# A change to a kernel

A Trainium2 kernel in raw Bass. Each change is traced through the code before it is run; then its result is given, and at the end why.

## The inputs

From the reference program:

~~~python
kernel_name = 'mk_flamingo_gated_d1_seqx_r8_9b323c'
~~~

The reference program's inputs, by name, type and shape:

~~~text
x: float32 [32, 64, 128]
ctx_1024: float32 [32, 64, 128]
mask_BxS2_bk0: bool [32, 64]
g_xattn: float32 [1]
g_ffn: float32 [1]
L0_xattn_g1: float32 [128]
L0_xattn_b1: float32 [128]
L0_xattn_g2: float32 [128]
L0_xattn_b2: float32 [128]
L0_xattn_Wq: float32 [128, 1024]
L0_xattn_Wkv: float32 [128, 2048]
L0_xattn_Wout: float32 [1024, 128]
L0_ffn_gate_w: float32 [8, 128]
L0_ffn_wi_gate: float32 [8, 512, 128]
L0_ffn_wi_up: float32 [8, 512, 128]
L0_ffn_wo: float32 [8, 128, 512]
~~~

## The kernel

This version passes the check below. Parts that the changes do not touch are left out, as marked.

~~~python
from contextlib import ExitStack
import concourse.bass as bass
from concourse import mybir
F32 = mybir.dt.float32
F32R = mybir.dt.float32r
BF16 = mybir.dt.bfloat16
U32 = mybir.dt.uint32
I32 = mybir.dt.int32
U8 = mybir.dt.uint8
ALU = mybir.AluOpType
ACT = mybir.ActivationFunctionType
AX_X = mybir.AxisListType.X
P = 128
B, S, D = 32, 64, 128
HEADS, DH = 16, 64
EPS = 1e-5
E, F = 8, 512
TOP_K = 2
N = B * S
CAP = max(int(N / E * 1.25), 1)
ROWS = TOP_K * CAP
SLOTS = E * ROWS
# ... lines 23 to 28 left out
GT = GB * S
# ... lines 30 to 32 left out
FC = F // P
SC = ROWS // P
NT = N // P
HEADS_OF_SLOT = {2: (0, 3), 3: (3, 6), 4: (6, 9), 5: (9, 12), 6: (12, 14), 7: (14, 16)}
assert ROWS % P == 0 and CAP <= 512 and NG % 2 == 0
def flamingo_block(nc, x, ctx_in, mask, g_xattn, g_ffn, g1, b1, g2, b2, Wq, Wkv, Wout,
                   gate_w, wi_gate, wi_up, wo, out):
    with ExitStack() as ctx:
        def sb(name, shape, dt=F32, scope=ctx):
            return scope.enter_context(nc.sbuf_tensor(name, shape, dt))
# ... lines 43 to 51 left out
        ident = sb("ident", [P, P])
        before = sb("before", [P, P], BF16)
        ones = sb("ones", [P, P], BF16)
        iota_i = sb("iota_i", [P, E], I32)
        iota_e = sb("iota_e", [P, E])
# ... lines 57 to 59 left out
        row_offset = sb("row_offset", [P, SC])
# ... lines 61 to 63 left out
        gate_t = sb("gate_t", [P, E])
# ... lines 65 to 67 left out
        A = sb("A", [P, 2, HEADS, D], F32R)
# ... lines 69 to 71 left out
        XT = sb("XT", [P, 2, 2, GB, P], F32R)
# ... lines 73 to 91 left out
        logits = sb("logits", [P, TC, E])
# ... lines 93 to 95 left out
        onehot = sb("onehot", [P, TC * TOP_K, E], BF16)
        counts = sb("counts", [P, TOP_K * E], BF16)
        placed = sb("placed", [P, TC * TOP_K, E])
# ... lines 99 to 110 left out
        row_i = sb("row_i", [P, 2, SC], U32)
        with ExitStack() as first:
            wq_sb = sb("wq_sb", [P, HEADS * DH], F32, first)
            wkv_sb = sb("wkv_sb", [P, 2 * HEADS * DH], F32, first)
            wout_sb = sb("wout_sb", [P, HEADS // 2, D], F32, first)
            gate_sb = sb("gate_sb", [E, D], F32, first)
            w_t = sb("w_t", [P, 3 * HEADS // 2, P], F32, first)
            empty = sb("empty", [P, SC, ROW], F32, first)
# ... lines 119 to 121 left out
        with ExitStack() as third:
            hid = sb("hid", [P, TOP_K, 2, FC, CAP], F32R, third)
            hid_full = sb("hid_full", [P, 4, CAP], F32, third)
            yet = sb("yet", [P, ROWS], F32, third)
            ye = sb("ye", [P, 2, SC, D], F32, third)
            silu = sb("silu", [P, 2, CAP], F32, third)
            xe_t = sb("xe_t", [P, 2, 2, SC * P], F32R, third)
            xe = sb("xe", [P, 2, SC, ROW], F32, third)
            ewt = sb("ewt", [P, 2, 3, 2, FC, P], F32R, third)
            ew = sb("ew", [P, 2, 3, FC, P], F32, third)
# ... lines 132 to 137 left out
        tr_bank = bank("tr")
        px_bank = bank("pxb")
        q_bank = [bank("q0"), bank("q1")]
        y_bank = bank("yb")
        r_bank = bank("rb")
        setup_banks = [sc_bank[0], sc_bank[1], tr_bank, px_bank, q_bank[0], q_bank[1]]
# ... lines 144 to 155 left out
        xt_done, xt_hi, xt_lo = sem("xt_done"), sem("xt_hi"), sem("xt_lo")
        q_done, q_hi, q_lo = sem("q_done"), sem("q_hi"), sem("q_lo")
        mask_ready = sem("mask_ready")
        s_done, max_done, exp_done = sem("s_done"), sem("max_done"), sem("exp_done")
# ... lines 160 to 168 left out
        slot_done = sem("slot_done")
# ... lines 170 to 172 left out
        in_xe = [sem("in_xe0"), sem("in_xe1")]
        turned, turned_hi, turned_lo, rows_done = sem("turned"), sem("turned_hi"), sem("turned_lo"), sem("rows_done")
        gu_done, silu_done, hid_done = sem("gu_done"), sem("silu_done"), sem("hid_done")
        hid_hi, hid_lo = sem("hid_hi"), [sem("hid_lo_first"), sem("hid_lo_second")]
        yet_done, yet_copied, ye_done, ye_copied, ye_free, y_sent = sem("yet_done"), sem("yet_copied"), sem("ye_done"), sem("ye_copied"), sem("ye_free"), sem("y_sent")
        waits_met = sem("waits_met")
        picked = [sem(f"picked{r}") for r in range(4)]
        part_done, final_done, stored = sem("part_done"), sem("final_done"), sem("stored")
        def apart(eng):
            eng.sem_inc(waits_met, 1)
        def schedule(eng, body):
            body(0, 0, False, False, True, True)
            body(1, 1, True, False, True, True)
            with eng.Fori(1, NG // 2 - 1) as it:
                body(it * 2, 0, True, True, True, True)
                body(it * 2 + 1, 1, True, True, True, True)
            body(NG - 2, 0, True, True, False, True)
            body(NG - 1, 1, True, True, False, False)
        def experts(eng, body):
            body(0, 0, 1)
            body(1, 1, 2)
            with eng.Fori(1, E // 2 - 1) as it:
                body(it * 2, 0, it + 1)
                body(it * 2 + 1, 1, it + 2)
# ... lines 197 to 203 stand in the diff
            return ap.rearrange(f"p {' '.join(names)} -> p ({' '.join(names)})")
        def turned_into(part, p, j):
            if j < 3:
                return flat(ewt[:, p, j, part])
            return xe_t[:, p, part, 0:512] if j == 3 else xe_t[:, p, part, 512:ROWS]
# ... lines 209 to 215 stand in the diff
        def _(sp):
            def load_tok(n, p):
                sp.dma_start(tok[0:S, p], ctx_in[n * GB:(n + 1) * GB].rearrange("b s d -> s b d")).then_inc(in_tok[p], 16)
                sp.dma_start(tok[S:P, p], x[n * GB:(n + 1) * GB].rearrange("b s d -> s b d")).then_inc(in_tok[p], 16)
                sp.dma_start(mask_u8[:, p], mask[n * GB:(n + 1) * GB].rearrange("b s -> (b s)").unsqueeze(0)
                             ).then_inc(in_tok[p], 16)
            def load_resid(n, p):
                sp.dma_start(x1[:, p], x_flat[n * GT:(n + 1) * GT, :].rearrange("(c p) d -> p c d", p=P)
                             ).then_inc(in_resid[p], 16)
            sp.dma_start(wq_sb[:], Wq).then_inc(in_qkv, 16)
            load_tok(0, 0)
            sp.dma_start(wkv_sb[:], Wkv).then_inc(in_qkv, 16)
            sp.dma_start(wout_sb[:], Wout.rearrange("(c p) e -> p c e", p=P)).then_inc(in_wout, 16)
            load_tok(1, 1)
            load_resid(0, 0)
            load_resid(1, 1)
            sp.wait_ge(empty_ready, 2)
            for e in range(E):
                sp.dma_start(x_slots[e * ROWS:(e + 1) * ROWS, :].rearrange("(c p) d -> p c d", p=P),
                             empty[:]).then_inc(slots_empty, 16)
            for c in range(TOP_K * NT // 4):
                sp.dma_start(y_tokens[c * 512:(c + 1) * 512, :].rearrange("(c p) d -> p c d", p=P),
                             empty[:, 0:4, 0:D]).then_inc(slots_empty, 16)
            for n in range(2, 5):
# ... lines 240 to 260 left out
            def load_expert(e, p):
# ... lines 262 to 264 left out
                sp.dma_start(ew[:, p, 2], wo[bass.ds(e, 1)].rearrange("o d (c f) -> d (o c) f", c=FC)
# ... lines 266 to 281 left out
            def next_expert(e, p):
                sp.wait_ge(turned, e * TURNS + TURNS)
# ... lines 284 to 286 left out
            with sp.Fori(0, E // 2 - 1) as it:
                next_expert(it * 2, 0)
                next_expert(it * 2 + 1, 1)
            sp.wait_ge(y_sent, 16 * SC * E)
# ... lines 291 to 301 left out
        def _(pool):
# ... lines 303 to 309 left out
            const(pool.memset(ident[:], 0.0))
            const(pool.memset(before[:], 0.0))
            pool.wait_ge(const_step, 2)
            const(pool.affine_select(out=ident[:], in_=ident[:], compare_op=ALU.not_equal, fill=1.0, base=0,
# ... lines 314 to 323 left out
            const(pool.iota(iota_i[:], [[1, E]], base=0, channel_multiplier=0))
            const(pool.iota(token_i[:], [[P, NT]], base=0, channel_multiplier=1))
            for k in range(TC * TOP_K):
                const(pool.memset(k_offset[:, k:k + 1], float(k % TOP_K * CAP)))
# ... lines 328 to 334 left out
            const(pool.affine_select(out=row_offset[:], in_=row_offset[:], compare_op=ALU.is_gt, fill=float(N),
                                     base=CAP, pattern=[[-P, SC]], channel_multiplier=-1))
# ... lines 337 to 348 left out
            def ln_gain(n, p):
                pool.wait_ge(normed_done, n + 1)
                pool.tensor_tensor(tok[:, p], tok[:, p], affine[:, 0:1, :].broadcast_to((P, GB, D)),
                                   ALU.mult).then_inc(scaled_done, 1)
# ... lines 353 to 361 left out
            ln_gain(0, 0)
            ln_shift(0, 0)
            ln_rstd(1)
            ln_gain(1, 1)
# ... lines 366 to 384 left out
                pool.tensor_copy(xn[:, p, :, D], token_f[:, bass.ds(n * TC, TC)]).then_inc(xn_done, 1)
            def count_tokens(n):
                pool.wait_ge(pos_done, n + 1)
                for c in range(TC):
                    pool.tensor_tensor(counts[:], counts[:], onehot[:, TOP_K * c:TOP_K * (c + 1), :].rearrange(
                        "p k e -> p (k e)"), ALU.add).then_inc(counts_step, 1)
                    pool.wait_ge(counts_step, n * TC + c + 2)
                pool.wait_ge(wts_done, n + 1)
                apart(pool)
                pool.tensor_copy(wts_all[:, bass.ds(n * TC, TC), :], wts_g[:]).then_inc(wts_kept, 1)
            def scatter(n, p, k):
                if k == 0:
                    pool.wait_ge(slot_done, n + 1)
                    apart(pool)
                for c in range(TC):
                    i = TOP_K * c + k
                    pool.indirect_dma_start(x_slots, bass.IndirectOffsetOnAxis(slot[:, p, i:i + 1], 0),
                                            xn[:, p, c], None, bounds_check=SLOTS - 1, oob_is_err=False
                                            ).then_inc(scattered[p], 16)
            pool.wait_ge(slots_empty, 16 * (E + TOP_K * NT // 4))
            def group(g, p, y, tail, ln, more):
                for i in range(HALVES):
                    normalise(g * HALVES + i, i)
# ... lines 408 to 420 stand in the diff
                    if tail and i == 6:
                        scatter(g - 2, p, 0)
                    if tail and i == 7:
                        scatter(g - 2, p, 1)
            schedule(pool, group)
            for n in (NG - 2, NG - 1):
                token_rstd(n)
                number_tokens(n, n % 2)
                count_tokens(n)
                scatter(n, n % 2, 0)
                scatter(n, n % 2, 1)
            def hidden_rest(e, f):
                pool.wait_ge(hid_hi, e * UNITS + f + 1)
                pool.tensor_tensor(hid[:, 0, 1, f], hid_full[:, f], hid[:, 0, 0, f].bitcast(F32),
                                   ALU.subtract).then_inc(hid_lo[0], 1)
            def send_rows(e, p, c):
                pool.indirect_dma_start(y_tokens, bass.IndirectOffsetOnAxis(row_i[:, p, c:c + 1], 0),
                                        ye[:, p, c], None, bounds_check=TOP_K * N - 1, oob_is_err=False
                                        ).then_inc(y_sent, 16)
            def rows_copied(e):
                pool.wait_ge(rows_done, e + 1)
                pool.wait_ge(ye_copied, e * 2 + 2)
                apart(pool)
            def expert(e, p, number):
                first = isinstance(e, int) and e == 0
                if not first:
                    if not (isinstance(e, int) and e == 1):
                        pool.wait_ge(y_sent, (e - 1) * 16 * SC)
                    pool.sem_inc(ye_free, 1)
                for f in range(FC):
                    hidden_rest(e, f)
                if not first:
                    rows_copied(e - 1)
                    for c in range(SC):
                        send_rows(e - 1, 1 - p, c)
            experts(pool, expert)
            pool.wait_ge(y_sent, (E - 1) * 16 * SC)
            rows_copied(E - 1)
            for c in range(SC):
                send_rows(E - 1, 1, c)
        @block.scalar
        def _(act):
# ... lines 463 to 467 left out
            for k in range(6):
                act.wait_ge(wt_done, k + 1)
                act.copy(flat(w_t[:, 4 * k:4 * k + 4]), setup_banks[k][:]).then_inc(wt_copied, 1)
            def xt_round(n, p, src):
                act.wait_ge(xt_done, n + 1)
                act.copy(flat(XT[:, p, 0]), src[:]).then_inc(xt_hi, 1)
            def X_round(n, p):
                if not (isinstance(n, int) and n < 2):
                    act.wait_ge(px_done, (n - 1) * HALVES)
                act.wait_ge(tok_done, n + 1)
                act.copy(X[:, p, 0], tok[:, p]).then_inc(X_hi, 1)
            X_round(0, 0)
            xt_round(0, 0, r_bank)
            def ab_round(k):
                act.wait_ge(ab_done, k + 1)
                h0 = 8 * (k % 4 // 2) + k % 2
                dst = (A if k < 4 else Bw)[:, 0, h0:h0 + 7:2]
                act.activation(dst, setup_banks[k % 6][:].rearrange("p (h d) -> p h d", h=4), ACT.Copy,
# ... lines 486 to 488 left out
            xt_round(1, 1, y_bank)
            def q_round(n, p, k):
                act.wait_ge(q_done, n * 8 + k + 1)
                act.copy(q[:, p, 0, :, 2 * k:2 * k + 2, :].rearrange("p b h s -> p h b s"),
# ... lines 493 to 501 left out
                    act.activation(probs[:, r, j], sc_bank[r][:, j * P:(j + 1) * P], ACT.Exp,
                                   bias=neg_max[:, r, j:j + 1], accum_out=sums[:, r, j:j + 1]
                                   ).then_inc(exp_done, 1)
            def probs_round(v, i, early):
                act.wait_ge(tr_done, v + 1)
                if not early:
                    act.wait_ge(px_done, v - 1)
                act.copy(probs_t[:, i % 2, 0], tr_bank[:]).then_inc(tr_hi, 1)
            def px_round(v, p, i):
                b, hf = divmod(i, 2)
                act.wait_ge(px_done, v + 1)
                act.copy(flat(px[:, p, 0, b, 8 * hf:8 * hf + 8]), px_bank[:]).then_inc(px_hi, 1)
            def copy_y(n):
                act.wait_ge(y_done, n + 1)
                act.copy(flat(yt[:]), y_bank[:, 0:GT]).then_inc(y_copied, 1)
            def copy_xnt(n):
                act.wait_ge(xnt_done, n + 1)
                act.copy(flat(xn_t[:]), r_bank[:, 0:GT]).then_inc(xnt_copied, 1)
            def gate_ratio(n):
                act.wait_ge(gap_done, n + 1)
                act.activation(ratio[:], gap[:], ACT.Exp).then_inc(ratio_done, 1)
            act.wait_ge(slots_empty, 16 * (E + TOP_K * NT // 4))
            def group(g, p, y, tail, ln, more):
                start = isinstance(g, int) and g == 0
                for i in range(HALVES):
                    u = g * HALVES + i
# ... lines 528 to 534 stand in the diff
                    if not (start and i < 1):
                        probs_round(u - 1, (i - 1) % 2, start and i < 3)
                    if tail and i == 2:
                        copy_xnt(g - 2)
                    if tail and i == 4:
# ... lines 540 to 546 stand in the diff
            probs_round(LAST - 1, 1, False)
            px_round(LAST - 1, 1, HALVES - 1)
            def turn_round(e, p, j):
                act.wait_ge(turned, e * TURNS + j + 1)
                dst = turned_into(0, p, j)
                act.copy(dst, turn_bank(e, j)[:, 0:dst.shape[1]]).then_inc(turned_hi, 1)
            copy_xnt(NG - 2)
            gate_ratio(NG - 2)
            copy_y(NG - 1)
            for j in range(3):
                turn_round(0, 0, j)
            copy_xnt(NG - 1)
            gate_ratio(NG - 1)
            turn_round(0, 0, 3)
            turn_round(0, 0, 4)
            def hid_round(e, u):
                k, f = divmod(u, FC)
                act.wait_ge(hid_done, e * UNITS + u + 1)
# ... lines 565 to 571 stand in the diff
                    act.wait_ge(gu_done, e * UNITS + u + 1)
                    act.activation(silu[:, u % 2], sc_bank[u % 2][:, 0:CAP], ACT.Silu).then_inc(silu_done, 1)
                    if not (first and u == 0):
                        if u == 0:
# ... lines 576 to 582 stand in the diff
                    if number is not None and u in TURN_AFTER:
                        turn_round(e + 1, 1 - p, TURN_AFTER[u])
            experts(act, expert)
            hid_round(E - 1, UNITS - 1)
            copy_yet(E - 1, 1)
        @block.tensor
        def _(pe):
            def product(o, w, v, n, start=True, stop=True, **kw):
                for t, (a, b) in enumerate(((0, 0), (0, 1), (1, 0))):
                    mm = pe.matmul(o, w(a), v(b), start=start and t == 0, stop=stop and t == 2, **kw)
                return mm
            pe.wait_ge(consts, 1)
            pe.wait_ge(in_qkv, 32)
            for k in range(6):
                for j in range(4):
                    c = 4 * k + j
                    src = wq_sb[:, c * P:(c + 1) * P] if c < 8 else wkv_sb[:, (c - 8) * P:(c - 7) * P]
                    mm = pe.transpose(setup_banks[k][:, j * P:(j + 1) * P], src, ident[:])
                mm.then_inc(wt_done, 1)
            def transpose_tok(n, p, dst):
                pe.wait_ge(tok_done, n + 1)
                for b in range(GB):
                    mm = pe.transpose(dst[:, b * P:(b + 1) * P], tok[:, p, b], ident[:])
                mm.then_inc(xt_done, 1)
            transpose_tok(0, 0, r_bank)
            pe.wait_ge(in_small, 48)
            pe.transpose(y_bank[:, 0:E], gate_sb[:], ident[0:E, 0:E]).then_inc(gate_done, 1)
            pe.wait_ge(in_wout, 16)
            pe.wait_ge(wt_copied, 6)
            for k in range(8):
                if k >= 6:
                    pe.wait_ge(ab_lo, k - 5)
                for j in range(4):
                    h = 8 * (k % 4 // 2) + 2 * j + k % 2
                    rows = slice(DH * (h % 2), DH * (h % 2) + DH)
                    if k < 4:
                        lhs, rhs = w_t[rows, h // 2], w_t[rows, 8 + h // 2]
                    else:
                        lhs, rhs = w_t[rows, 16 + h // 2], wout_sb[rows, h // 2]
                    mm = pe.matmul(setup_banks[k % 6][:, j * P:(j + 1) * P], lhs, rhs, start=True, stop=True)
                mm.then_inc(ab_done, 1)
            def project(n, p, k, fresh=False):
                if not fresh:
                    pe.wait_ge(q_lo, n * 8 + k - 1)
                for h in (2 * k, 2 * k + 1):
                    mm = product(q_bank[k % 2][:, (h % 2) * GT:(h % 2 + 1) * GT], lambda a: A[:, a, h],
                                 lambda b: XT[:, p, b, :, S:P], GT)
                mm.then_inc(q_done, 1)
            pe.wait_ge(gate_copied, 1)
            transpose_tok(1, 1, y_bank)
            pe.wait_ge(ab_lo, 8)
            pe.wait_ge(xt_lo, 1)
            for k in range(8):
                project(0, 0, k, fresh=k < 2)
# ... lines 637 to 644 stand in the diff
                pe.matmul(s[:, :, 0:S], ones[0:1, :], mask_g[:, p, b:b + 1].broadcast_to((1, PAIRS, S)),
                          start=True, stop=False, skip_group_check=True)
                for j in range(PAIRS):
                    h = 2 * (PAIRS * hf + j)
                    mm = product(s[:, j], lambda a: flat(q[:, p, a, b, h:h + 2]), lambda c: XT[:, p, c, b], P,
                                 start=False, stop=j == PAIRS - 1, skip_group_check=True)
                mm.then_inc(s_done, 1)
            def transpose_probs(v, i, early):
                pe.wait_ge(norm_done, v + 1)
                if not early:
                    pe.wait_ge(tr_lo, v)
                for j in range(PAIRS):
                    mm = pe.transpose(tr_bank[:, j * P:(j + 1) * P], probs[:, i % 2, j], ident[:])
                mm.then_inc(tr_done, 1)
            def mix(v, p, i, early):
                pe.wait_ge(tr_lo, v + 1)
                if i == 0:
                    pe.wait_ge(X_lo, 1 if early else mix_group[0] + 1)
                if not early:
                    pe.wait_ge(px_lo, v)
                product(px_bank[:], lambda a: X[:, p, a, i // 2], lambda b: probs_t[:, i % 2, b], 512
                        ).then_inc(px_done, 1)
            mix_group = [0]
            def out_heads(n, p, h0, h1):
# ... lines 669 to 671 left out
                for h in range(h0, h1):
                    mm = product(y_bank[:, 0:GT], lambda a: Bw[:, a, h], lambda b: px[:, p, b, :, h], GT,
                                 start=h == 0, stop=h == HEADS - 1)
                if h1 == HEADS:
                    mm.then_inc(y_done, 1)
            def transpose_y(n):
                pe.wait_ge(y_copied, n + 2)
                for c in range(TC):
                    mm = pe.transpose(r_bank[:, c * P:(c + 1) * P], yt[:, c], ident[:])
                mm.then_inc(yt_done, 1)
            def transpose_xn(n, p):
                pe.wait_ge(xn_done, n * (TC + 1) + TC + 1)
                for c in range(TC):
                    mm = pe.transpose(r_bank[:, c * P:(c + 1) * P], xn[:, p, c, 0:D], ident[:])
                mm.then_inc(xnt_done, 1)
            def route_logits(n):
                pe.wait_ge(xnt_copied, n + 1)
                for c in range(TC):
                    mm = pe.matmul(r_bank[:, c * E:(c + 1) * E], xn_t[:, c], gate_t[:], start=True, stop=True)
                mm.then_inc(logits_done, 1)
            def positions(n):
                pe.wait_ge(onehot_done, n + 1)
                pe.wait_ge(counts_step, n * TC + 1)
                for c in range(TC):
                    o = r_bank[:, 64 + c * TOP_K * E:64 + (c + 1) * TOP_K * E]
                    hot = [flat(onehot[:, TOP_K * a:TOP_K * (a + 1)]) for a in range(c + 1)]
                    pe.matmul(o, before[:], hot[c], start=True, stop=False)
                    for a in range(c):
                        pe.matmul(o, ones[:], hot[a], start=False, stop=False)
                    mm = pe.matmul(o, ones[:], counts[:], start=False, stop=True)
                mm.then_inc(pos_done, 1)
            def group(g, p, y, tail, ln, more):
                start = isinstance(g, int) and g == 0
                for i in range(HALVES):
                    u = g * HALVES + i
                    mix_group[0] = g
                    scores(g, p, u, i, start and i < 2)
                    if more:
                        if i == 0:
                            pe.wait_ge(xt_lo, g + 2)
                        project(g + 1, 1 - p, i)
                    if tail and i == 0:
                        if isinstance(g, int) and g == NG - 1:
                            pass
                        transpose_y(g - 2)
                    if tail and i == 2:
                        transpose_xn(g - 2, p)
                    if tail and i == 3:
                        route_logits(g - 2)
                    if tail and i == 5:
# ... lines 722 to 728 stand in the diff
                    if not (start and i < 2):
                        mix(u - 2, p if i >= 2 else 1 - p, (i - 2) % HALVES, start and i == 2)
                    if not (start and i < 1):
                        transpose_probs(u - 1, i - 1, start and i == 1)
            schedule(pe, group)
            transpose_y(NG - 2)
            mix(LAST - 2, 1, HALVES - 2, False)
            transpose_probs(LAST - 1, 1, False)
            transpose_xn(NG - 2, 0)
            mix(LAST - 1, 1, HALVES - 1, False)
            route_logits(NG - 2)
            out_heads(NG - 1, 1, 0, HEADS)
# ... lines 741 to 747 stand in the diff
                    pe.wait_ge(in_xe[p], number * 16)
                chunks = (ew[:, p, j, c] for c in range(FC)) if j < 3 else (
                    xe[:, p, c, 0:D] for c in range((j - 3) * 4, min(SC, (j - 2) * 4)))
                for c, chunk in enumerate(chunks):
                    mm = pe.transpose(turn_bank(e, j)[:, c * P:(c + 1) * P], chunk, ident[:])
                mm.then_inc(turned, 1)
            turn(0, 0, 0, 1)
            pe.wait_ge(slot_done, NG - 1)
            transpose_y(NG - 1)
            turn(0, 0, 1, 1)
            transpose_xn(NG - 1, 1)
            turn(0, 0, 2, 1)
            route_logits(NG - 1)
            positions(NG - 1)
            pe.wait_ge(slot_done, NG)
            turn(0, 0, 3, 1)
            turn(0, 0, 4, 1)
            def gate_up(e, p, u):
                k, f = divmod(u, FC)
                if not (isinstance(e, int) and e == 0 and u < 2):
                    pe.wait_ge(hid_done, e * UNITS + u - 1)
                for j, b in enumerate((sc_bank[u % 2], q_bank[u % 2])):
# ... lines 770 to 812 stand in the diff
                dve.wait_ge(in_tok[p], loads * 48)
                for b in range(GB):
                    dve.bn_stats(stats[:, b], tok[:, p, b]).then_inc(stats_step, 1)
                dve.wait_ge(stats_step, n * 2 * GB + GB)
                if not isinstance(n, int):
                    apart(dve)
                for b in range(GB):
                    dve.bn_aggr(moments[:, b], stats[:, b]).then_inc(stats_step, 1)
            def ln_normalise(n, p):
                dve.wait_ge(rstd_step, n * 2 + 2)
                for b in range(GB):
                    ins = dve.tensor_scalar(tok[:, p, b], tok[:, p, b], moments[:, b, 0:1], rstd[:, b:b + 1],
                                            ALU.subtract, ALU.mult)
                ins.then_inc(normed_done, 1)
            def rest(out_lo, full, hi, wait_for, value, done, scale=None):
                dve.wait_ge(wait_for, value)
                if scale is None:
                    dve.tensor_tensor(out_lo, full, hi.bitcast(F32), ALU.subtract).then_inc(done, 1)
                else:
                    dve.scalar_tensor_tensor(out_lo, full, scale, hi.bitcast(F32), ALU.mult, ALU.subtract
                                             ).then_inc(done, 1)
            def xt_rest(n, p, src):
                rest(flat(XT[:, p, 1]), src[:], flat(XT[:, p, 0]), xt_hi, n + 1, xt_lo)
# ... lines 836 to 844 left out
            dve.tensor_copy(gate_t[:], y_bank[:, 0:E]).then_inc(gate_copied, 1)
            xt_rest(0, 0, r_bank)
            for k in range(8):
                dst = A if k < 4 else Bw
                h0 = 8 * (k % 4 // 2) + k % 2
                rest(dst[:, 1, h0:h0 + 7:2], setup_banks[k % 6][:].rearrange("p (h d) -> p h d", h=4),
                     dst[:, 0, h0:h0 + 7:2], ab_hi, k + 1, ab_lo, SCALE if k < 4 else None)
            xt_rest(1, 1, y_bank)
            def q_rest(n, p, k):
# ... lines 854 to 859 left out
                ins.then_inc(q_lo, 1)
# ... lines 861 to 871 left out
            def px_rest(v, p, i):
                b, hf = divmod(i, 2)
                rest(flat(px[:, p, 1, b, 8 * hf:8 * hf + 8]), px_bank[:], flat(px[:, p, 0, b, 8 * hf:8 * hf + 8]),
                     px_hi, v + 1, px_lo)
            def probs_rest(v, i):
                rest(probs_t[:, i % 2, 1], tr_bank[:], probs_t[:, i % 2, 0], tr_hi, v + 1, tr_lo)
            def residual(n, p, nh):
                dve.wait_ge(yt_done, n + 1)
                dve.wait_ge(in_resid[p], nh * 16 + 16)
                dve.scalar_tensor_tensor(flat(x1[:, p]), r_bank[:, 0:GT], tanhs[:, 0:1], flat(x1[:, p]),
# ... lines 882 to 896 left out
            def route(n):
# ... lines 898 to 904 left out
                step(dve.tensor_copy(flat(logits[:]), r_bank[:, 0:TC * E]))
# ... lines 906 to 911 left out
                dve.tensor_tensor(onehot[:], iota_e[:].unsqueeze(1).broadcast_to((P, TC * TOP_K, E)),
                                  choice[:].unsqueeze(2).broadcast_to((P, TC * TOP_K, E)), ALU.is_equal
# ... lines 914 to 916 left out
            def place(n, p):
# ... lines 918 to 922 left out
                    dve.wait_ge(place_step, n * PLACE + done[0])
                dve.wait_ge(ratio_done, n + 1)
                dve.wait_ge(pos_done, n + 1)
                step(dve.tensor_tensor(placed[:], r_bank[:, 64:64 + TC * TOP_K * E].rearrange(
                         "p (c e) -> p c e", e=E), onehot[:], ALU.mult),
                     dve.tensor_scalar(ratio1[:], ratio[:], 1.0, None, ALU.add),
                     dve.scalar_tensor_tensor(base[:], choice[:], float(ROWS), k_offset[:], ALU.mult, ALU.add))
                step(dve.tensor_reduce(pos[:], placed[:], AX_X, ALU.add),
                     dve.reciprocal(wts[:, :, 0], ratio1[:]))
                step(dve.tensor_tensor(base_k[:], base[:], pos[:], ALU.add),
                     dve.tensor_scalar(valid[:], pos[:], float(CAP), None, ALU.is_lt),
                     dve.tensor_tensor(wts[:, :, 1], ratio[:], wts[:, :, 0], ALU.mult))
                step(dve.scalar_tensor_tensor(moved[:], base_k[:], float(-SLOTS), valid[:], ALU.add, ALU.mult))
                dve.tensor_scalar(slot[:, p], moved[:], float(SLOTS), None, ALU.add).then_inc(slot_done, 1)
                dve.wait_ge(wts_kept, n + 1)
                dve.tensor_scalar(wts_g[:], wts[:], tanhs[:, 1:2], None, ALU.mult).then_inc(wts_done, 1)
                assert done[0] == PLACE
            dve.wait_ge(tanh_done, 1)
            dve.wait_ge(consts, 1)
            half = [None]
            def group(g, p, y, tail, ln, more):
                start = isinstance(g, int) and g == 0
                gh = g // 2 if isinstance(g, int) else half[0]
                for i in range(HALVES):
                    u = g * HALVES + i
                    row_recip(u, i)
                    if more:
                        q_rest(g + 1, 1 - p, i)
                    if not (start and i < 2):
                        px_rest(u - 2, p if i >= 2 else 1 - p, (i - 2) % HALVES)
                    if not (not more and i == 7):
                        row_max(u + 1, i + 1, start and i < 1)
                    if not (start and i < 1):
                        probs_rest(u - 1, i - 1)
                    if tail and i == 0:
# ... lines 958 to 974 stand in the diff
            group(1, 1, True, False, True, True)
            with dve.Fori(1, NG // 2 - 1) as it:
                half[0] = it
                group(it * 2, 0, True, True, True, True)
                group(it * 2 + 1, 1, True, True, True, True)
            group(NG - 2, 0, True, True, False, True)
            group(NG - 1, 1, True, True, False, False)
            residual(NG - 2, 0, NG // 2 - 1)
            px_rest(LAST - 2, 1, HALVES - 2)
            probs_rest(LAST - 1, 1)
            token_norm(NG - 2, 0)
            px_rest(LAST - 1, 1, HALVES - 1)
            route(NG - 2)
            place(NG - 2, 0)
            def turn_rest(e, p, j):
                dst, hi = turned_into(1, p, j), turned_into(0, p, j)
                rest(dst, turn_bank(e, j)[:, 0:dst.shape[1]], hi, turned_hi, e * TURNS + j + 1, turned_lo)
            turn_rest(0, 0, 0)
            residual(NG - 1, 1, NG // 2 - 1)
            turn_rest(0, 0, 1)
            token_norm(NG - 1, 1)
            turn_rest(0, 0, 2)
            route(NG - 1)
            place(NG - 1, 1)
            turn_rest(0, 0, 3)
# ... lines 1000 to 1010 stand in the diff
                    dve.wait_ge(silu_done, e * UNITS + u + 1)
                    if u >= FC:
                        dve.wait_ge(hid_lo[0], e * FC + u - FC + 1)
                    dve.tensor_tensor(hid_full[:, u % 4], silu[:, u % 2], q_bank[u % 2][:, 0:CAP], ALU.mult
                                      ).then_inc(hid_done, 1)
                    if u == 0 and not first:
# ... lines 1017 to 1026 stand in the diff
                    dve.wait_ge(ye_free, e)
                dve.tensor_tensor(row_i[:, p], xe[:, p, :, D], row_offset[:], ALU.add).then_inc(rows_done, 1)
# ... lines 1029 to 1035 stand in the diff
                dve.wait_ge(picked[r], 16 * TOP_K)
                for c in range(4 * r, 4 * r + 4):
                    dve.scalar_tensor_tensor(part[:, c], y_pick[:, 0, c], wts_all[:, c, 0:1], x1_all[:, c],
                                             ALU.mult, ALU.add).then_inc(part_done, 1)
                dve.wait_ge(part_done, 4 * r + 4)
                for c in range(4 * r, 4 * r + 4):
                    dve.scalar_tensor_tensor(final[:, c], y_pick[:, 1, c], wts_all[:, c, 1:2], part[:, c],
                                             ALU.mult, ALU.add).then_inc(final_done, 1)
_INS = ['x', 'ctx_1024', 'mask_BxS2_bk0', 'g_xattn', 'g_ffn', 'L0_xattn_g1', 'L0_xattn_b1', 'L0_xattn_g2',
        'L0_xattn_b2', 'L0_xattn_Wq', 'L0_xattn_Wkv', 'L0_xattn_Wout', 'L0_ffn_gate_w', 'L0_ffn_wi_gate',
        'L0_ffn_wi_up', 'L0_ffn_wo']
_OUT = ((32, 64, 128), 'float32')
def kernel(**inputs):
    import numpy as _np
    import concourse.bacc as _bacc
    from concourse import mybir as _mybir
    from concourse.bass_utils import run_bass_kernel_spmd as _run
    nc = _bacc.Bacc("TRN2", target_bir_lowering=False, num_devices=1)
    arrays, args = {}, []
    for name in _INS:
        a = _np.ascontiguousarray(inputs[name])
        arrays[f"in_{name}_dram"] = a
        args.append(nc.dram_tensor(f"in_{name}_dram", a.shape, _mybir.dt.from_np(a.dtype), kind="ExternalInput").ap())
    out = nc.dram_tensor("out_0_dram", _OUT[0], _mybir.dt.from_np(_np.dtype(_OUT[1])), kind="ExternalOutput").ap()
# ... lines 1060 to 1062 left out
~~~

## The check

Each version is built for the chip and then run in the instruction-level simulator with its race detector on. The run must end, and the outputs must be finite and agree with the reference within bounds. A version can fail by a data race, a semaphore race, a deadlock, NaN or inf, wrong values, a read of memory that it has not written, or a refusal by the build. The simulator fills memory that was never written with NaN and refuses most reads of bytes that still belong to an earlier tile.

## Change 1, to the kernel above

~~~diff
--- before.py
+++ after.py
@@ -197,7 +197,10 @@
             body(E - 2, 0, E // 2)
             body(E - 1, 1, None)
         TURNS = 5
-        TURN_AFTER = {1: 0, 3: 1, 4: 2, 5: 3, 6: 4}
+        TURN_AFTER = {0: 0, 1: 1, 2: 2, 5: 3, 6: 4}
+        TURN_BANK = (tr_bank, r_bank, tr_bank, r_bank, tr_bank)
+        BACK_BANK = (r_bank, tr_bank)
+        Y_BANK = (px_bank, y_bank)
         UNITS = TOP_K * FC
         def flat(ap):
             names = "abcdef"[:ap.ndim - 1]
@@ -209,7 +212,7 @@
         def turn_bank(e, j):
             if isinstance(e, int) and e == 0:
                 return (sc_bank[0], sc_bank[1], q_bank[0], r_bank, tr_bank)[j]
-            return r_bank if j % 2 else tr_bank
+            return TURN_BANK[j]
         LAST = NG * HALVES
         block = ctx.enter_context(nc.Block())
         @block.sync
@@ -408,13 +411,13 @@
                     if tail and i == 0:
                         token_rstd(g - 2)
                         number_tokens(g - 2, p)
-                    if ln and i == 2:
+                    if ln and i == 1:
                         ln_rstd(g + 2)
-                    if more and i == 3:
+                    if more and i == 2:
                         split_tok(g + 1, 1 - p)
+                    if ln and i == 3:
+                        ln_gain(g + 2, p)
                     if ln and i == 4:
-                        ln_gain(g + 2, p)
-                    if ln and i == 5:
                         ln_shift(g + 2, p)
                     if tail and i == 5:
                         count_tokens(g - 2)
@@ -528,7 +531,7 @@
                     softmax(u, i, start and i < 2)
                     if more:
                         q_round(g + 1, 1 - p, i)
-                    if more and i == 3:
+                    if more and i == 1:
                         X_round(g + 1, 1 - p)
                     if not (start and i < 2):
                         px_round(u - 2, p if i >= 2 else 1 - p, (i - 2) % HALVES)
@@ -540,7 +543,7 @@
                         gate_ratio(g - 2)
                     if y and i == 7:
                         copy_y(g - 1)
-                    if ln and i == 7:
+                    if ln and i == 6:
                         xt_round(g + 2, p, r_bank)
             schedule(act, group)
             px_round(LAST - 2, 1, HALVES - 2)
@@ -565,7 +568,7 @@
                 act.copy(hid[:, k, 0, f], hid_full[:, u % 4]).then_inc(hid_hi, 1)
             def copy_yet(e, k):
                 act.wait_ge(yet_done, e * TOP_K + k + 1)
-                act.copy(yet[:, k * CAP:(k + 1) * CAP], px_bank[:, 0:CAP]).then_inc(yet_copied, 1)
+                act.copy(yet[:, k * CAP:(k + 1) * CAP], Y_BANK[k][:, 0:CAP]).then_inc(yet_copied, 1)
             def expert(e, p, number):
                 first = isinstance(e, int) and e == 0
                 for u in range(UNITS):
@@ -576,7 +579,7 @@
                             hid_round(e - 1, UNITS - 1)
                         else:
                             hid_round(e, u - 1)
-                    if u == 3 and not first:
+                    if u == 2 and not first:
                         copy_yet(e - 1, 1)
                     if u == 6:
                         copy_yet(e, 0)
@@ -637,8 +640,9 @@
             def scores(g, p, u, i, early):
                 b, hf = divmod(i, 2)
                 if i == 0:
-                    pe.wait_ge(q_lo, g * 8 + 8)
                     pe.wait_ge(mask_ready, g + 1)
+                if i < 2:
+                    pe.wait_ge(q_lo, g * 8 + 4 * i + 4)
                 if not early:
                     pe.wait_ge(exp_done, (u - 1) * PAIRS)
                 s = sc_bank[i % 2][:].rearrange("p (j k) -> p j k", j=PAIRS)
@@ -722,7 +726,7 @@
                         positions(g - 2)
                     if y and i >= 2:
                         out_heads(g - 1, 1 - p, *HEADS_OF_SLOT[i])
-                    if ln and i == 7:
+                    if ln and i == 6:
                         if tail:
                             pe.wait_ge(slot_done, g - 1)
                         transpose_tok(g + 2, p, r_bank)
@@ -741,7 +745,12 @@
             positions(NG - 2)
             def turn(e, p, j, number):
                 if not (isinstance(e, int) and e == 0):
-                    pe.wait_ge(turned_lo, e * TURNS + j - 1)
+                    if j < 3:
+                        pe.wait_ge(turned_lo, e * TURNS + max(j - 1, 0))
+                    elif not (isinstance(e, int) and e == 1):
+                        pe.wait_ge(ye_copied, (e - 2) * 2 + j - 2)
+                    else:
+                        pe.wait_ge(turned_lo, e * TURNS + j - 1)
                 if j == 0:
                     pe.wait_ge(in_ew[p], number * 48)
                 if j == 3:
@@ -770,43 +779,41 @@
                     mm = product(b[:, 0:CAP], lambda a: ewt[:, p, j, a, f],
                                  lambda c: xe_t[:, p, c, k * CAP:(k + 1) * CAP], CAP)
                 mm.then_inc(gu_done, 1)
-            def down(e, p, k):
-                pe.wait_ge(hid_lo[k], (e + 1) * FC)
-                if not (isinstance(e, int) and e == 0 and k == 0):
-                    pe.wait_ge(yet_copied, e * TOP_K + k)
-                if k == 0 and not (isinstance(e, int) and e == 0):
-                    pe.wait_ge(ye_copied, e * 2)
-                for f in range(FC):
-                    mm = product(px_bank[:, 0:CAP], lambda a: ewt[:, p, 2, a, f], lambda b: hid[:, k, b, f], CAP,
-                                 start=f == 0, stop=f == FC - 1)
-                mm.then_inc(yet_done, 1)
-            def turn_back(e):
-                pe.wait_ge(yet_copied, e * TOP_K + 2)
-                if not (isinstance(e, int) and e == 0):
-                    pe.wait_ge(ye_copied, e * 2)
-                for c in range(SC):
-                    b, o = (y_bank, c) if c < 4 else (px_bank, 3)
-                    mm = pe.transpose(b[:, o * P:(o + 1) * P], yet[:, c * P:(c + 1) * P], ident[:])
-                    if c == 3:
-                        mm.then_inc(ye_done, 1)
+            def down(e, p, k, f):
+                pe.wait_ge(hid_lo[k], e * FC + f + 1)
+                if f == 0 and not (isinstance(e, int) and e == 0):
+                    pe.wait_ge(yet_copied, e * TOP_K + k - 1)
+                mm = product(Y_BANK[k][:, 0:CAP], lambda a: ewt[:, p, 2, a, f], lambda b: hid[:, k, b, f], CAP,
+                             start=f == 0, stop=f == FC - 1)
+                if f == FC - 1:
+                    mm.then_inc(yet_done, 1)
+            def turn_back(e, piece, last=False):
+                if piece == 0:
+                    pe.wait_ge(yet_copied, e * TOP_K + 2)
+                if not last:
+                    pe.wait_ge(turned_lo, (e + 2) * TURNS + 2 + piece)
+                for c in range(4 * piece, min(SC, 4 * piece + 4)):
+                    mm = pe.transpose(BACK_BANK[piece][:, c % 4 * P:(c % 4 + 1) * P], yet[:, c * P:(c + 1) * P],
+                                      ident[:])
                 mm.then_inc(ye_done, 1)
             def expert(e, p, number):
                 first = isinstance(e, int) and e == 0
+                pe.wait_ge(turned_lo, e * TURNS + TURNS)
                 for u in range(UNITS):
-                    if u == 0:
-                        pe.wait_ge(turned_lo, e * TURNS + TURNS)
                     gate_up(e, p, u)
-                    if u == 1 and not first:
-                        down(e - 1, 1 - p, 1)
-                    if u == 3 and not first:
-                        turn_back(e - 1)
-                    if u == 5:
-                        down(e, p, 0)
+                    if u >= 2:
+                        down(e, p, (u - 2) // FC, (u - 2) % FC)
+                    elif not first:
+                        down(e - 1, 1 - p, 1, FC - 2 + u)
                     if number is not None and u in TURN_AFTER:
                         turn(e + 1, 1 - p, TURN_AFTER[u], number)
+                    if u in (3, 4) and not first:
+                        turn_back(e - 1, u - 3, last=number is None)
             experts(pe, expert)
-            down(E - 1, 1, 1)
-            turn_back(E - 1)
+            down(E - 1, 1, 1, FC - 2)
+            down(E - 1, 1, 1, FC - 1)
+            turn_back(E - 1, 0, last=True)
+            turn_back(E - 1, 1, last=True)
         @block.vector
         def _(dve):
             def ln_stats(n, p, loads):
@@ -958,17 +965,17 @@
                         residual(g - 2, p, gh - 1)
                     if tail and i == 1:
                         token_norm(g - 2, p)
-                    if ln and i == 2:
+                    if ln and i == 1:
                         ln_stats(g + 2, p, gh + 2)
                     if more and i == 3:
                         group_mask(g + 1, 1 - p)
                     if tail and i == 3:
                         route(g - 2)
-                    if ln and i == 4:
+                    if ln and i == 2:
                         ln_normalise(g + 2, p)
                     if tail and i == 5:
                         place(g - 2, p)
-                    if ln and i == 7:
+                    if ln and i == 6:
                         xt_rest(g + 2, p, r_bank)
             row_max(0, 0, True)
             group(0, 0, False, False, True, True)
@@ -1000,11 +1007,10 @@
             turn_rest(0, 0, 4)
             def hidden_rest(e, f):
                 rest(hid[:, 1, 1, f], hid_full[:, f], hid[:, 1, 0, f], hid_hi, e * UNITS + FC + f + 1, hid_lo[1])
-            def copy_rows(e, p):
-                dve.wait_ge(ye_done, e * 2 + 1)
-                dve.tensor_copy(flat(ye[:, p, 0:4]), y_bank[:]).then_inc(ye_copied, 1)
-                dve.wait_ge(ye_done, e * 2 + 2)
-                dve.tensor_copy(ye[:, p, 4], px_bank[:, 3 * P:4 * P]).then_inc(ye_copied, 1)
+            def copy_rows(e, p, piece):
+                dve.wait_ge(ye_done, e * 2 + piece + 1)
+                dst = flat(ye[:, p, 4 * piece:min(SC, 4 * piece + 4)])
+                dve.tensor_copy(dst, BACK_BANK[piece][:, 0:dst.shape[1]]).then_inc(ye_copied, 1)
             def expert(e, p, number):
                 first = isinstance(e, int) and e == 0
                 for u in range(UNITS):
@@ -1017,10 +1023,10 @@
                         hidden_rest(e - 1, FC - 1)
                     if u > FC:
                         hidden_rest(e, u - FC - 1)
-                    if u == 4 and not first:
-                        if not (isinstance(e, int) and e == 1):
-                            dve.wait_ge(ye_free, e - 1)
-                        copy_rows(e - 1, 1 - p)
+                    if u == 3 and not first and not (isinstance(e, int) and e == 1):
+                        dve.wait_ge(ye_free, e - 1)
+                    if u in (3, 4) and not first:
+                        copy_rows(e - 1, 1 - p, u - 3)
                     if number is not None and u in TURN_AFTER:
                         turn_rest(e + 1, 1 - p, TURN_AFTER[u])
                 if not first:
@@ -1029,7 +1035,8 @@
             experts(dve, expert)
             hidden_rest(E - 1, FC - 1)
             dve.wait_ge(ye_free, E - 1)
-            copy_rows(E - 1, 1)
+            copy_rows(E - 1, 1, 0)
+            copy_rows(E - 1, 1, 1)
             dve.wait_ge(in_x1, 16)
             dve.wait_ge(wts_kept, NG + 1)
             for r in range(4):
~~~

### Trace

**Step 1. The hunks in order.**
- Tables: `TURN_AFTER` becomes `{0: 0, 1: 1, 2: 2, 5: 3, 6: 4}`. New are `TURN_BANK`, `BACK_BANK = (r_bank, tr_bank)` and `Y_BANK = (px_bank, y_bank)`.
- `turn_bank` returns `TURN_BANK[j]` for e > 0.
- Pool `group`: `ln_rstd` moves 2→1, `split_tok` 3→2, `ln_gain` 4→3, `ln_shift` 5→4 (tok, X, rstd).
- ACT `group`: `X_round` moves 3→1 and `xt_round` 7→6 (XT hi, r_bank).
- ACT `copy_yet` reads `Y_BANK[k]`, and the call for e-1 moves from u 3 to 2.
- PE `scores`: the q_lo wait is split over i = 0 and i = 1.
- PE `transpose_tok` moves 7→6 (r_bank, xt_done).
- PE `turn`: new waits on turned_lo and ye_copied.
- PE `down` goes per f, `turn_back` per piece, and the order in `expert` changes.
- DVE `group`: `ln_stats` moves 2→1, `ln_normalise` 4→2, `xt_rest` 7→6.
- DVE `copy_rows` goes per piece, with ye_free at u = 3, and there are two calls at the end.

**Step 2. `TURN_BANK` and `turn_bank`.** The tuple gives tr, r, tr, r, tr, which equals the old `r_bank if j % 2 else tr_bank`. All five indices exist, and nothing changes.

**Step 3. Normalisation moves on Pool and DVE.** Does an order invert between the engines? In a tail group, DVE at i=1 runs `token_norm(g-2)` before `ln_stats(g+2)`. Pool has `token_rstd` at i=0 and `ln_rstd` at i=1, so the order is the same. `ln_normalise` on DVE at i=2 waits rstd_step n*2+2 from Pool i=1. Pool `ln_gain` at i=3 waits normed_done g+3 from DVE i=2, and `ln_shift` follows at i=4. Each wait points to an equal or earlier half. The bodies of `ln_rstd` and `ln_shift` are left out.

**Step 4. `X_round` at i=1.** It waits `px_done >= (n - 1) * HALVES`. With n = g+1 that is 8g, the end of `mix(8g-1)`, which PE issues at i=1 of group g. Does PE need anything later from ACT for that mix? It needs tr_lo 8g, from `probs_round(8g-1)` on ACT at i=0. There is no cycle. The last reader of X[:, 1-p] for group g-1 is that same mix, so the overwrite is ordered. Pool `split_tok` at i=2 follows ACT's i=1. In group 0 the px_done wait is skipped, and X[:, 1] has had no reader yet.

**Step 5. The q_lo split.** `scores` at i=0 has hf=0, so h = 2j and pairs reach head 7. These are projections k = 0..3, and the wait is g*8+4. At i=1, heads 8..15 need k = 4..7, and the wait is g*8+8. For g=0 the values are 4 and 8. Later halves follow the second wait on the PE queue. Covered.

**Step 6. `transpose_tok` and r_bank at i=6.** The tail wait is slot_done g-1, which `place(g-2)` gives at DVE i=5 after its reads of r_bank. tok_done g+3 comes from Pool at i=4. The r_bank side is ordered, and the next user is `transpose_y` in the next group.

**Step 7. XT at i=6.** What else does the moved block touch? `act.copy(flat(XT[:, p, 0]), src[:]).then_inc(xt_hi, 1)` overwrites all GB samples of XT hi for parity p. Group g+2 has the parity of group g. Who still reads XT[:, p]? `scores` uses `lambda c: XT[:, p, c, b]` with `b, hf = divmod(i, 2)`. At i=7, b=3 and hf=1, so XT[:, p, 0, 3] and XT[:, p, 1, 3] are read for the last four head pairs of group g.

By hand for group 0 (p=0, ln True):
- PE at i=6: scores(6), project(1, 1, 6), `transpose_tok(2, 0, r_bank)` raising xt_done to 3, mix(4), transpose_probs(5). At i=7: scores(7), which reads XT[:, 0, c, 3].
- ACT at i=6: softmax(6), q_round, px_round(4), probs_round(5) and then `xt_round(2, 0, r_bank)`. Its only own wait is `act.wait_ge(xt_done, n + 1)`, that is 3.

Before the change the transpose stood after scores(7) on the PE queue. PE matmuls complete in program order, by the Trainium skill's page on TensorE, so xt_done then implied that scores(7) had ended. Now xt_done is raised before scores(7) is issued.

**Step 8. Could another semaphore order them?** probs_round(5) on ACT waits tr_done 6, from transpose_probs(5) on PE, which also precedes scores(7). px_round(4) waits px_done 5, earlier still. softmax(6) depends on scores(6). q_round(1, 1, 6) depends on q_done 15, from the project at i=6. None needs s_done of scores(7), as the unit numbers show.

In the other direction, scores(7) waits exp_done (7-1)*4 = 24, from softmax(5), which is before `xt_round`. Its q_lo wait applies only for i < 2. So neither side waits for the other.

The lo half differs. `xt_rest` on DVE at i=6 stands after `row_max(u + 1, ...)`, and row_max(7) needs the scores of unit 7, so the write to XT[:, p, 1] is held. ACT's write of the hi half has no such predecessor.

In time, ACT becomes free for `xt_round` about when transpose_probs(5) ends, which is also when PE starts scores(7). The overlap is likely, not remote. The pattern repeats in every group with ln: 0, 1, the loop, and up to NG-3.

**Step 9. The expert phase: turns.** turn(e+1, j=0) at u=0 waits turned_lo (e+1)*5, so tr_bank is free. j=1 waits the same count, after the older j=3 on r_bank was read. j=2 waits +1. `turn_back(e-1, 0)` at u=3 writes r_bank after (e+1)*5+2, and piece 1 writes tr_bank after +3. DVE makes those rests at u = 1 and 2. Turn j=3 at u=5 waits ye_copied (e-1)*2+1, and j=4 waits (e-1)*2+2. With e+1 = 1 nothing has been turned back, and the turned_lo branch applies. These banks are consistent.

**Step 10. `down`, yet and ye.** k=0 waits yet_copied 2e-1 and k=1 waits 2e, each the previous copy from the same bank. For e=0 it is skipped on fresh banks. down(e-1, 1, 2) at u=0 needs the rest that DVE made at u=7; f=3 at u=1 needs the one at DVE u=0. ACT `copy_yet(e-1, 1)` at u=2 follows, then `turn_back` at u=3. `copy_yet(e, 0)` waits for `down` f=3 of k=0 at PE u=5, after both turn_backs on PE, so yet is not overwritten early. DVE's ye_free wait moves to u=3, while Pool raises ye_free at the start of its expert body. No deadlock shows.

**Step 11. Weighing.** The fault met first is in group 0: ACT `xt_round(2, 0)` writes XT[:, 0, 0, 3] while PE scores(7) reads it, with no ordering path. A race detector should report it on any schedule. Wrong scores for the last sample's upper heads could follow, but the race is met first. Steps 9 and 10 give no earlier stop. The forecast is a data race.

Verdict before the run: it fails with a data race (chance of passing: 4 in 100).

### Result

The version failed with a data race.

~~~text
RaceCondition: Single-core race (core 0)
WRITE(XT) without proper synchronization with prior op READ(XT) which is PE instruction #302, but this WRITE is only synchronized with PE instructions through #289.
Prior Instruction I-2497 :  PE Matmult out=[dt.float32@sc1_set+384:[[512, 128], [1, 128]]] in=[dt.float32r@XT_set+384:[[2048, 128], [1, 128]], dt.float32r@q_set+8064:[[16384, 128], [1, 128]]] start_tensor_calc=False stop_tensor_calc=True tile_size=(128, 128) tile_position=(0, 0)  update:S[s_done]++1
Current Instruction I-1108 : ACT TensorCopy wait:S[xt_done]>=3 out=[dt.float32r@XT_set:[[2048, 128], [1, 512]]] in=[dt.float32@rb_set:[[512, 128], [1, 512]]]  update:S[xt_hi]++1
~~~

## Trying a fix

Step 7 found it: the unsynchronised WRITE(XT) is ACT `xt_round(2, 0, r_bank)`, released by xt_done >= 3; the READ(XT) is the last product of scores(7). ACT must also wait for that unit's s_done, (n - 1) * HALVES, which leaves the early transpose in place.

~~~diff
--- before.py
+++ after.py
@@ -473,4 +473,6 @@
                 act.copy(flat(w_t[:, 4 * k:4 * k + 4]), setup_banks[k][:]).then_inc(wt_copied, 1)
             def xt_round(n, p, src):
+                if not (isinstance(n, int) and n < 2):
+                    act.wait_ge(s_done, (n - 1) * HALVES)
                 act.wait_ge(xt_done, n + 1)
                 act.copy(flat(XT[:, p, 0]), src[:]).then_inc(xt_hi, 1)
~~~

For n = 2 the wait is s_done >= 8, raised by scores(7), so every XT read of group 0 ends first; later groups shift by 8. Setup calls skip it. scores(7) needs exp_done 24, already raised by softmax(5), and nothing before it on PE needs ACT past `probs_round(5)`, so no cycle shows. The lo half follows xt_hi. The remaining risk is a fault hidden in left-out lines or in the expert phase. Chance of passing: 80 in 100.

The patched version passed the check.

The run bears out the cause and shows no second fault in the simulator; the patched version was not run on a chip. The patch cures the fault. It gives up the overlap of ACT's hi copy with the last scores of the group; the early transpose stays. In the forecast, "every XT read of group 0 ends first" is false: `project(1, 1, 7)` follows scores(7), but reads parity 1, which `xt_round(2, 0, r_bank)` leaves alone.

## Why change 1 failed

The deciding rule comes from the code: of PE's own work, a semaphore that PE raises covers only what stands up to its increment. Before the change `transpose_tok` stood at i == 7, behind `scores(g, p, u, i, ...)`, and by the Trainium skill's TensorE page matmuls complete in program order, so xt_done implied that the scores had finished. The big picture page calls unsynced access to the same memory a real hazard, so a chip could compute scores from the tokens of group 2. Chip behaviour is not run.

The trace in hindsight. The forecast before the run of the change was right, by the real cause. Steps 7 and 8 decided it.

Step 4 is false in "it needs tr_lo 8g, from `probs_round(8g-1)` on ACT": tr_lo is raised by `probs_rest` on DVE, after tr_hi from `probs_round`.

Step 10 is false in "skipped on fresh banks": px_bank served `mix` and y_bank served `out_heads` before. The turned_lo wait of 5 at the start of `expert` stands behind their last copies.

Step 6 is false for group 0 in "the next user is `transpose_y` in the next group": group 1 runs with tail False, so its first r_bank user is `transpose_tok(3, 1, r_bank)`. The wait for xt_lo 3 at i = 0 of group 1 comes before it on the PE queue, so the bank is still ordered.

Step 3 (`ln_rstd`), step 6 (tok_done) and step 8 (the wait inside `row_max`) rested on left-out lines. The patched version keeps the new expert phase and passed, so its run agrees with steps 9 and 10 in finding no stop there.

To carry over. When a producer that refills a double-buffered operand moves earlier, find the last read of that parity on the consuming queue and check that a wait at or before the write, directly or through a chain over other engines, covers that read. Check the hi and lo writers separately, since one may be held by an unrelated wait.
